# A change to a kernel

A Trainium2 kernel in raw Bass. Each change is traced through the code before it is run; then its result is given, and at the end why.

## The inputs

The reference program's inputs, by name, type and shape:

~~~text
x: float32 [1250, 1024]
src: int32 [40000]
dst: int32 [40000]
L0_gnn_W1: float32 [1024, 1500]
L0_gnn_b1: float32 [1500]
L0_gnn_W2: float32 [1500, 1024]
L0_gnn_b2: float32 [1024]
L0_ffn_W: float32 [1024, 1024]
L0_ffn_Wp: float32 [256, 1024]
L0_ffn_bp: float32 [256]
L0_ffn_sim: float32 [256, 4]
L0_ffn_temp: float32 [1]
L0_ffn_Wd0: float32 [1, 1024]
L0_ffn_Wu0: float32 [1024, 1]
L0_ffn_Wd1: float32 [2, 1024]
L0_ffn_Wu1: float32 [1024, 2]
L0_ffn_Wd2: float32 [4, 1024]
L0_ffn_Wu2: float32 [1024, 4]
L0_ffn_Wd3: float32 [8, 1024]
L0_ffn_Wu3: float32 [1024, 8]
~~~

## The kernel

This version passes the check below. Parts that the changes do not touch are left out, as marked.

~~~python
from contextlib import ExitStack
from math import sqrt
import numpy as np
import concourse.bass as bass
from concourse import mybir
ALU = mybir.AluOpType
ACT = mybir.ActivationFunctionType
F32 = mybir.dt.float32
F16 = mybir.dt.float16
I32 = mybir.dt.int32
AX_X = mybir.AxisListType.X
P = 128
N = 1250
D = 1024
MID = 1500
E = 40000
PROJ = 256
RANKS = (1, 2, 4, 8)
NEXP = len(RANKS)
R = sum(RANKS)
PD = PROJ + R
CLAMP_MAX = float(np.log(1.0 / 0.01))
NT = -(-N // P)
FT = D // P
MT = -(-MID // P)
W = 32
NWIN = NT * P // W
WPT = P // W
KEYS = NT * W
NCH = -(-E // P)
CG = -(-NCH // P)
CROWS = CG * P
DSPLIT = [(0, 417), (417, 417), (834, 416)]
MIDP = MT * P
HALF = MIDP // 2
GP = 96
X_SCALE = 1024.0
T1_SCALE = 8.0
KG = 4
KRING = 16
SRING = 32
SLOTS = MT + 1
def rows(t, n):
    return min(P, n - t * P)
def window_slots():
    out = []
    for w in range(NWIN):
        u0, u1 = (min(1.0, sqrt(v * W / N)) for v in (w, w + 1))
        p = u1 - u0
        out.append(int(E * p + 5 * sqrt(E * p * (1 - p)) + P - 2) // P + 1)
    return out
WSLOTS = window_slots()
WFIRST = [sum(WSLOTS[:w]) for w in range(NWIN + 1)]
NSLOT = WFIRST[NWIN]
assert NSLOT <= 512
NG = -(-NSLOT // KG)
NBLK = -(-NSLOT // P)
REST_WINS = [w for w in range(NWIN) if P * WSLOTS[w] + 1 > 2048]
REST_TILES = 1 + max(REST_WINS) // WPT
assert REST_WINS == list(range(WPT * REST_TILES))
FSLOT = 24
NF = -(-NSLOT // FSLOT)
AHEAD = 5
def feature_pieces(i):
    out, c, end = [], i * FSLOT, min((i + 1) * FSLOT, NSLOT)
    while c < end:
        n = min(end - c, P - c % P)
        out.append((c // P, c % P, n, (c - i * FSLOT) * P))
        c += n
    return out
def by_group(pairs):
    out = {NG: []}
    for group, item in pairs:
        out.setdefault(min(group, NG), []).append(item)
    return out
def tile_ends(tiles, later):
    return [(WFIRST[WPT * g + WPT + (g < REST_TILES)] // KG + later, g) for g in tiles]
ACT_STATS = 6
STATS_AT = by_group((2 + 6 * t, t) for t in range(ACT_STATS))
BN_AT = by_group((6 + 8 * (t - ACT_STATS), t) for t in range(ACT_STATS, NT))
STATS_END = 36
POOL_LO = 7
BATCHES = ((0, 2), (2, 4), (4, 6), (6, 8), (8, 9), (9, 10))
DEG_AT = by_group(tile_ends(range(NT), 3))
OUT_AT = by_group(tile_ends(range(NT), 4))
VAL_AT, HI_AT = (by_group((max(STATS_END + 8, group) + 2 * (g - b0), g) for b0, b1 in BATCHES for g in range(b0, b1)
                          for group, _ in tile_ends([b1 - 1], later)) for later in (11, 10))
SQ_A = 6
SQ_GROUPS = [44 + 8 * i for i in range(SQ_A)]
SQ_AT = by_group((group, i) for i, group in enumerate(SQ_GROUPS))
LOAD_AT = {}
for i, group in enumerate(SQ_GROUPS):
    LOAD_AT.setdefault(min(NF - 1, group // (FSLOT // KG) + 2), []).append(i + 2)
SQ1_AT = {0: range(SQ_A, SQ_A + 3), 1: range(SQ_A + 3, SQ_A + 7), 2: range(SQ_A + 7, 2 * FT)}
W1_AT = {f: range(*v) for f, v in {3: (0, 2), 4: (2, 5), 5: (5, 9), 6: (9, 12), 7: (12, 16)}.items()}
W2_AT = {7: (0, 1, 2), 8: (3, 4, 5), 9: (6, 7, 8), 10: (9, 10), 11: (11,)}
def build(nc, x, src_rows, dst_rows, ranges, line, member, W1, b1, W2, b2, WT, WpdT, bp, simT, temp, WuT, out):
    with ExitStack() as ctx:
        def sb(name, shape, dt):
            return ctx.enter_context(nc.sbuf_tensor(name, shape, dt))
        def sem(name):
            return ctx.enter_context(nc.semaphore(name))
# ... lines 103 to 107 left out
            def __init__(self, arena, size):
                self.arena, self.at, self.size = arena, 0, size
            def take(self, n, dt=F16):
                words = n * (2 if dt != F16 else 1)
                v = self.arena[:, self.at:self.at + words]
                self.at += words
                assert self.at <= self.size, (self.at, self.size)
                return v if dt == F16 else v.bitcast(dt)
# ... lines 116 to 180 left out
        ones = sb("ones", [P, P], F32)
# ... lines 182 to 189 left out
        flag_i = sb("flag_i", [1, 2], I32)
        cols = sb("cols", [P, 176], F32)
        used_cols = [0]
        def col(n):
            used_cols[0] += n
            assert used_cols[0] <= 176
            return cols[:, used_cols[0] - n:used_cols[0]]
        cmin, cmax, bcol, badc = col(CG), col(CG), col(2), col(2)
        xsum, xss, nmean, rstd = col(NT), col(NT), col(NT), col(NT)
        isd, xscale, xbias = col(NT), col(NT), col(NT)
        degv, ntmp, minus_half = col(NT), col(5), col(NT)
        eps_c, bigc, temp_c, tempe = col(1), col(2), col(1), col(1)
        b1c, b1s = col(MT), col(MT)
        small = sb("small", [P, 320], F32)
        used_small = [0]
        def sm(n):
            used_small[0] += n
            assert used_small[0] <= 320
            return small[:, used_small[0] - n:used_small[0]]
# ... lines 209 to 214 left out
        stats, mv, lnr = sm(12), sm(2), sm(4)
        W1_, B1_, T1_, W2_, H_, PD_, WW_, WU_ = range(8)
        Z_, G_ = B1_, T1_
        C_H, C_P, C_B, C_L = range(4)
# ... lines 219 to 222 left out
        bank = [ctx.enter_context(nc.psum_tensor(f"bank{i}", [P, 512], F32)) for i in range(8)]
        rest_dram = nc.dram_tensor("adj_rest_dram", (P, NT * NT * P), F16, kind="Internal").ap()
        S = {}
        class Sems:
            def __getitem__(self, name):
                if name not in S:
                    S[name] = sem(name)
                return S[name]
        S_ = Sems()
# ... lines 232 to 236 left out
        class Link:
            def __init__(self, eng, s):
                self.eng, self.s, self.n = eng, S_[s], 0
            def __call__(self, ins):
                self.n += 1
                ins.then_inc(self.s, 1)
                self.eng.wait_ge(self.s, self.n)
        loads = [("sq", "W1", k, h * HALF, HALF) for k in range(FT) for h in range(2)]
        loads += [("split", "W1", k, h * HALF, HALF) for k in range(FT) for h in range(2)]
# ... lines 246 to 254 left out
        for kind, *_ in loads:
            squares.append(squares[-1] + (kind == "sq"))
        def stage_freed(eng, i):
            if loads[i][0] == "sq":
                eng.wait_ge(S_["stage_sq"], squares[i + 1])
            else:
                eng.wait_ge(S_["stage_lo"], i + 1 - squares[i + 1])
        def places(a, k, c0):
            if a == "W1":
                v = arena3[:, :].rearrange("p (s h k n) -> p s h k n", s=SLOTS, h=2, k=FT)
                q = slice(1 + c0 // P, 1 + (c0 + HALF) // P)
                return v[:, q, 0, k, :], v[:, q, 1, k, :], W1_
            if a == "W2":
                return w2_slot[k][:, 0, :], w2_slot[k][:, 1, :], W2_
            if a == "Wpd":
                return wpd_hi[:, k, :], wpd_lo[:, k, :], PD_
            return w_hi[:, k, :], w_lo[:, k, :], WW_
        NCONST = 12
        block = ctx.enter_context(nc.Block())
        @block.sync
        def _(sp):
            sp.dma_start(dst_i[:], dst_rows.rearrange("(j p) e -> p j e", p=P)).then_inc(S_["edges_in"], 16)
            sp.dma_start(src_i[:], src_rows.rearrange("(j p) e -> p j e", p=P)).then_inc(S_["edges_in"], 16)
            sp.dma_start(rng_sb[0:NWIN, :], ranges).then_inc(S_["ranges_in"], 16)
# ... lines 279 to 283 left out
            def load(i):
                kind, a, k, c0, n = loads[i]
                if i >= 2:
                    stage_freed(sp, i - 2)
                m = rows(k, nrows[a])
                sp.dma_start(stage[0:m, i % 2, 0:n], dram[a][k * P:k * P + m, c0:c0 + n])\
                    .then_inc(stage_in[i % 2], 16)
# ... lines 291 to 318 left out
        def _(gp):
# ... lines 320 to 326 left out
            for o, pattern, base, mult in ((win_edge[:], [[W, 2]], 0, W), (chunk_row[:], [[P, CG]], 0, 1),
                                           (chunk_up, [[1, CROWS]], 1, 0), (chunk_down, [[-1, CROWS]], CROWS, 0),
                                           (iota16[:], [[1, KEYS]], 0, 0), (win_key[:], [[KEYS, NWIN]], 0, 0)):
                gp.iota(o, pattern, base=base, channel_multiplier=mult,
                        allow_small_or_imprecise_dtypes=True).then_inc(S_["consts"], 1)
            for o, v in ((zero16[:], 0.0), (ones16[:], 1.0), (ones[:], 1.0)):
                gp.memset(o, v).then_inc(S_["consts"], 1)
            gp.wait_ge(S_["cleared"], 6)
            gp.dma_start(b1c, b1).then_inc(S_["b1_in"], 16)
            gp.memset(feat_rows, 1.0).then_inc(S_["feat_ones"], 1)
            gp.wait_ge(S_["feat_ones"], 1)
            def source_lo(g):
                m = rows(g, N)
                gp.wait_ge(S_["xhi_made"], g + 1)
                gp.tensor_tensor(xs_lo[0:m, g, :], x_raw[0:m, g, :], xs_hi[0:m, g, :], ALU.subtract)\
                    .then_inc(S_["xlo_made"], 1)
            glink = Link(gp, "link_g")
            def invert_root(square, out, tmp):
                glink(gp.tensor_tensor(out, square, minus_half[:, 0:square.shape[1]], ALU.pow))
                glink(gp.tensor_tensor(tmp, out, out, ALU.mult))
                glink(gp.tensor_tensor(tmp, tmp, square, ALU.mult))
                glink(gp.tensor_scalar(tmp, tmp, -0.5, 1.5, ALU.mult, ALU.add))
                glink(gp.tensor_tensor(out, out, tmp, ALU.mult))
            def invert_std():
                gp.wait_ge(S_["x_ss"], ACT_STATS)
                gp.wait_ge(S_["bn_made"], NT - ACT_STATS)
                glink(gp.tensor_scalar(xss, xss, 1.0 / D, 1e-5, ALU.mult, ALU.add))
                invert_root(xss, rstd, xsum)
            def factors(b):
                c = slice(*BATCHES[b])
                gp.wait_ge(S_["degree_out"], c.stop)
                glink(gp.tensor_scalar(degv[:, c], degv[:, c], 1.0, None, ALU.max))
                invert_root(degv[:, c], isd[:, c], ntmp[:, 0:c.stop - c.start])
                glink(gp.tensor_tensor(xscale[:, c], isd[:, c], rstd[:, c], ALU.mult))
                glink(gp.tensor_scalar(xscale[:, c], xscale[:, c], X_SCALE, None, ALU.mult))
                gp.tensor_tensor(xbias[:, c], xscale[:, c], nmean[:, c], ALU.mult).then_inc(S_["factors_made"], 1)
            def sources():
                invert_std()
                lo = 0
                for b, (first, _) in enumerate(BATCHES):
                    factors(b)
                    while lo < min(first - 1, POOL_LO):
                        source_lo(lo)
                        lo += 1
                for g in range(lo, POOL_LO):
                    source_lo(g)
            rest_f32 = adj_rest.rearrange("p t d -> p (t d)").bitcast(F32)
            gp.memset(rest_f32, 0.0).then_inc(S_["rest_zero"], 1)
            gp.wait_ge(S_["flag_set"], 1)
            bad = gp.value_load(flag_i[0:1, 0:1], min_val=0, max_val=2 * NWIN)
            with gp.If(bad == 0):
                sources()
                gp.wait_ge(S_["rest_made"], len(REST_WINS))
            with gp.Else():
                gp.wait_ge(S_["rest_made"], NWIN)
# ... lines 382 to 390 left out
            for t in range(NT):
                m = rows(t, N)
                gp.wait_ge(xr_in[t], 16)
                gp.tensor_tensor(x2[0:m, t, :], x2[0:m, t, :], row_bc[0:m, 0:D], ALU.add).then_inc(S_["x2_b"], 1)
            gp.wait_ge(S_["x2_b"], NT)
            gp.dma_start(sim_bc[:], simT.partition_broadcast(P)).then_inc(S_["sim_in"], 16)
# ... lines 397 to 411 left out
        def _(dve):
            V = nc.vector
            link = Link(dve, "link_v")
            for o, v in ((cols[:], 0.0), (small[:], 0.0), (gate[:], 0.0), (start16, 1.0)):
                V.memset(o, v).then_inc(S_["cleared"], 1)
            dve.wait_ge(S_["cleared"], 4)
            V.memset(eps_c, 1e-5).then_inc(S_["cleared"], 1)
            V.memset(minus_half, -0.5).then_inc(S_["cleared"], 1)
            dve.wait_ge(S_["edges_in"], 32)
            V.tensor_reduce(cmin, dst_i, AX_X, ALU.min)
# ... lines 422 to 441 left out
            dve.wait_ge(S_["flag_sum"], 1)
            V.tensor_copy(flag_i[0:1, 0:1], bank[7][0:1, 0:1]).then_inc(S_["flag_set"], 1)
            dve.wait_ge(S_["sources_cut"], 1)
            V.tensor_scalar(src_low, sq_i, 15, None, ALU.bitwise_and).then_inc(S_["sources_cut"], 1)
# ... lines 446 to 453 left out
            V.tensor_scalar(up_i, src_i, P.bit_length() - 1, None, ALU.logical_shift_right)
            link(V.tensor_scalar(dst_i, dst_i, W - 1, None, ALU.bitwise_and))
            V.scalar_tensor_tensor(keys[:, 0], up_i, float(W), dst_i, ALU.mult, ALU.add).then_inc(S_["keys_ready"], 1)
            dve.wait_ge(S_["flag_set"], 1)
            def x_val(g):
                m = rows(g, N)
                dve.wait_ge(S_["factors_made"], 1 + [g < b1 for _, b1 in BATCHES].index(True))
                V.tensor_scalar(x_raw[0:m, g, :], x_raw[0:m, g, :], xscale[0:m, g:g + 1], xbias[0:m, g:g + 1],
                                ALU.mult, ALU.add).then_inc(S_["xval_made"], 1)
            def invert_root(root, square, out, tmp, link):
                link(V.reciprocal(out, root))
                link(V.tensor_tensor(tmp, out, out, ALU.mult))
                link(V.tensor_tensor(tmp, tmp, square, ALU.mult))
                link(V.tensor_scalar(tmp, tmp, -0.5, 1.5, ALU.mult, ALU.add))
                link(V.tensor_tensor(out, out, tmp, ALU.mult))
            def source_lo(g):
                m = rows(g, N)
                dve.wait_ge(S_["xhi_made"], g + 1)
                V.tensor_tensor(xs_lo[0:m, g, :], x_raw[0:m, g, :], xs_hi[0:m, g, :], ALU.subtract)\
                    .then_inc(S_["xlo_made_v"], 1)
            def x_stats(t, link):
                m = rows(t, N)
                dve.wait_ge(x_in[t], 16)
                for j in range(2):
                    ins = V.bn_stats(stats[0:m, 6 * j:6 * j + 6], x_raw[0:m, t, j * 512:(j + 1) * 512])
                link(ins)
                link(V.bn_aggr(mv[0:m, :], stats[0:m, :].rearrange("p (a b) -> p a b", a=2)))
                V.tensor_scalar(nmean[0:m, t:t + 1], mv[0:m, 0:1], -1.0, None, ALU.mult)
                V.tensor_scalar(xss[0:m, t:t + 1], mv[0:m, 1:2], float(D), None, ALU.mult).then_inc(S_["bn_made"], 1)
            def short_path():
                link = Link(dve, "link_fast")
                dve.wait_ge(S_["turned"], 1)
                V.tensor_copy(key_col[:, 0:NSLOT], bank[4][:, 0:NSLOT]).then_inc(S_["turned_used"], 1)
                dve.wait_ge(S_["turned_used"], 1)
                for w in range(NWIN):
                    for n in range(WFIRST[w], WFIRST[w + 1]):
                        if n % KG == 0:
                            for t in BN_AT.get(n // KG, ()):
                                x_stats(t, link)
                            for g in VAL_AT.get(n // KG, ()):
                                x_val(g)
                        if n % KG == 0 and n >= KRING:
                            dve.wait_ge(S_["key_used"], (n - KRING) // KG + 1)
                        ins = V.tensor_scalar(key_hot[:, n % KRING, :], iota16[:], float(KEYS * w),
                                              key_col[:, n:n + 1], ALU.add, ALU.is_equal)
                        if n % KG == KG - 1 or n == NSLOT - 1:
                            ins.then_inc(S_["key_made"], 1)
                for g in VAL_AT[NG]:
                    x_val(g)
                for g in range(POOL_LO, NT):
                    source_lo(g)
            def long_path():
                link = Link(dve, "link_slow")
                for i, c in enumerate((key_col, src_col)):
                    dve.wait_ge(S_["turned"], i + 1)
                    V.tensor_copy(c[:, 0:CROWS], bank[4 + i][:, 0:CROWS]).then_inc(S_["turned_used"], 1)
                dve.wait_ge(S_["turned_used"], 2)
                with dve.Fori(0, NWIN) as w:
                    with dve.Fori(0, NCH) as c:
                        dve.wait_ge(S_["slow_used"], w * NCH + c + 1)
                        V.tensor_scalar(src_hot[:, 0, :], iota16[:, 0:P], src_col[:, bass.ds(c, 1)], None, ALU.is_equal)
                        V.tensor_scalar(key_hot[:, 0, :], iota16[:], win_key[:, bass.ds(w, 1)],
                                        key_col[:, bass.ds(c, 1)], ALU.add, ALU.is_equal)\
                            .then_inc(S_["slow_made"], 1)
                for t in range(ACT_STATS, NT):
                    x_stats(t, link)
                for g in range(NT):
                    x_val(g)
                for g in range(POOL_LO, NT):
                    source_lo(g)
            bad = dve.value_load(flag_i[0:1, 0:1], min_val=0, max_val=2 * NWIN)
            with dve.If(bad == 0):
                short_path()
            with dve.Else():
                long_path()
            link(V.tensor_scalar(xss, degv, 2048.0, None, ALU.is_gt))
            V.tensor_reduce(bigc[:, 0:1], xss, AX_X, ALU.max).then_inc(S_["big_col"], 1)
            for j in range(3):
                if j == 2:
                    dve.wait_ge(S_["bcast_made"], 1)
                for i in range(4 * j, min(4 * j + 4, NT)):
                    ins = V.tensor_scalar(val[:, j % 2, (i % 4) * P:(i % 4 + 1) * P], ident[:], isd[:, i:i + 1],
                                          None, ALU.mult)
                ins.then_inc(S_["diag_made"], 1)
                if j == 0:
                    dve.wait_ge(S_["big_sum"], 1)
                    V.tensor_copy(flag_i[0:1, 1:2], bank[6][0:1, 0:1]).then_inc(S_["big_set"], 1)
            def pow2(cs, link):
                link(V.tensor_scalar(bound[:, cs], bound[:, cs], 1e-30, None, ALU.max))
                link(V.tensor_scalar(ipw.bitcast(I32)[:, cs], bound.bitcast(I32)[:, cs], 0x7F800000, None,
                                     ALU.bitwise_and))
                link(V.tensor_scalar(pw.bitcast(I32)[:, cs], ipw.bitcast(I32)[:, cs], -1.0, float(268 << 23),
                                     ALU.mult, ALU.add))
                link(V.tensor_scalar(ipw.bitcast(I32)[:, cs], ipw.bitcast(I32)[:, cs], float(-(14 << 23)), None,
                                     ALU.add))
            def split_lo(i):
                kind, a, k, c0, n = loads[i]
                m = rows(k, nrows[a])
                dve.wait_ge(S_["stage_hi"], i + 1 - squares[i + 1])
                hi, lo, p = places(a, k, c0)
                src = stage[0:m, i % 2, 0:n]
                if a == "W1":
                    src = src.rearrange("p (s n) -> p s n", n=P)
                V.scalar_tensor_tensor(lo[0:m], src, pw[0:m, p:p + 1], hi[0:m], ALU.mult, ALU.subtract)\
                    .then_inc(S_["stage_lo"], 1)
            def norms_ready(n):
                dve.wait_ge(S_["norm_done"], n)
            def t1_val(i):
                f, (n0, n) = i // 3, DSPLIT[i % 3]
                if i % 3 == 0:
                    dve.wait_ge(S_["t1_mm"], f + 1)
                if i == 0:
                    dve.wait_ge(S_["bcast_used"], 3)
                if i >= 2:
                    dve.wait_ge(S_["t1_lo"], i - 1)
                V.tensor_tensor(val[:, i % 2, 0:n], bank[3 * (f % 2) + i % 3][:, 0:n], row_bc[:, n0:n0 + n], ALU.mult)\
                    .then_inc(S_["t1_val"], 1)
            def t1_lo(i):
                f, (n0, n) = i // 3, DSPLIT[i % 3]
                dve.wait_ge(S_["t1_hi"], i + 1)
                V.tensor_tensor(t1T[1][:, f, n0:n0 + n], val[:, i % 2, 0:n], t1T[0][:, f, n0:n0 + n], ALU.subtract)\
                    .then_inc(S_["t1_lo"], 1)
# ... lines 576 to 619 left out
            link(V.tensor_tensor(coef[:, 6:7], coef[:, 6:7], pw[:, zc], ALU.mult))
            V.tensor_scalar(zcoef, isd, coef[:, 6:7], None, ALU.mult).then_inc(S_["z_coef"], 1)
            link(V.tensor_scalar(ocoef, isd, ipw[:, zc], None, ALU.mult))
            for t in range(NT):
# ... lines 624 to 637 left out
            def x2_tile(t):
# ... lines 639 to 647 left out
                dve.wait_ge(S_["x2_done"], t + 1)
                for j in range(2):
                    ins = V.bn_stats(stats[0:m, 6 * j:6 * j + 6], x2[0:m, t, j * 512:(j + 1) * 512])
                link(ins)
                V.bn_aggr(mv[0:m, :], stats[0:m, :].rearrange("p (a b) -> p a b", a=2)).then_inc(S_["ln_var"], 1)
                dve.wait_ge(S_["ln_std"], t + 1)
                link(V.tensor_scalar(mv[0:m, 1:2], mv[0:m, 1:2], 1e-5, None, ALU.add))
                invert_root(lnr[0:m, 0:1], mv[0:m, 1:2], lnr[0:m, 1:2], ntmp[0:m, 0:1], link)
                link(V.tensor_scalar(lnr[0:m, 2:3], lnr[0:m, 1:2], X_SCALE, None, ALU.mult))
                V.scalar_tensor_tensor(lnr[0:m, 3:4], mv[0:m, 0:1], -1.0, lnr[0:m, 2:3], ALU.mult, ALU.mult)\
                    .then_inc(S_["ln_coef"], 1)
            def yT_lo_tile(t):
                m = rows(t, N)
                for j in range(2):
                    dve.wait_ge(S_["yt_hi"], 2 * t + j + 1)
                    V.tensor_tensor(yT_lo[:, 4 * j:4 * j + 4, t * P:t * P + m],
                                    bank[6 + j][:, :].rearrange("p (k d) -> p k d", k=4)[:, :, 0:m],
                                    yT_hi[:, 4 * j:4 * j + 4, t * P:t * P + m], ALU.subtract)\
                        .then_inc(S_["yt_lo"], 1)
# ... lines 667 to 683 left out
            def sim_products(t):
                m = rows(t, N)
                dve.wait_ge(S_["p_val"], t + 1)
                for e in range(NEXP):
                    V.tensor_tensor_reduce(out=scratch[0:m, :], in0=pr[0:m, t, :], in1=sim_bc[0:m, e, :],
                                           scale=1.0, scalar=0.0, op0=ALU.mult, op1=ALU.add,
                                           accum_out=dots[0:m, t, e:e + 1]).then_inc(S_["dots_made"], 1)
                    dve.wait_ge(S_["dots_made"], NEXP * t + e + 1)
# ... lines 692 to 694 left out
            for t in range(NT):
# ... lines 696 to 701 left out
                V.scalar_tensor_tensor(pr[0:m, t, :], b[0:m, 0:PROJ], coef[0:m, C_P:C_P + 1], bp_bc[0:m, :],
                                       ALU.mult, ALU.add).then_inc(S_["p_val"], 1)
                V.tensor_scalar(down[0:m, t, :], b[0:m, PROJ:PD], coef[0:m, C_P:C_P + 1], None, ALU.mult)\
                    .then_inc(S_["p_used"], 1)
# ... lines 706 to 711 left out
            def each(v):
                return v.unsqueeze(2).to_broadcast([P, NT, NEXP])
# ... lines 714 to 754 left out
            for t in range(NT):
# ... lines 756 to 760 left out
                for j in range(2):
                    V.scalar_tensor_tensor(res[t % 2][0:m, j * 512:(j + 1) * 512], bank[q + j][0:m, :],
                                           coef[0:m, C_B:C_B + 1], x2[0:m, t, j * 512:(j + 1) * 512],
                                           ALU.mult, ALU.add).then_inc(S_["res_half"], 1)
                dve.wait_ge(S_["res_half"], 2 * t + 2)
                dve.wait_ge(S_["l_mm"], t + 1)
# ... lines 767 to 772 left out
        def _(act):
            A = nc.scalar.activation
            link = Link(act, "link_a")
            last_note = [None]
            def note_free():
                if last_note[0]:
                    act.wait_ge(S_[last_note[0][0]], last_note[0][1])
            def noted(name, value):
                last_note[0] = (name, value)
            def x_stats(t, link):
                m = rows(t, N)
                act.wait_ge(x_in[t], 16)
                if t == 0:
                    act.wait_ge(S_["cleared"], 6)
                note_free()
                link(A(junk[0:m, :], x_raw[0:m, t, :], ACT.Copy, accum_out=xsum[0:m, t:t + 1]))
                link(A(nmean[0:m, t:t + 1], xsum[0:m, t:t + 1], ACT.Copy, scale=-1.0 / D))
                A(junk[0:m, :], x_raw[0:m, t, :], ACT.Square, bias=nmean[0:m, t:t + 1],
                  accum_out=xss[0:m, t:t + 1]).then_inc(S_["x_ss"], 1)
                noted("x_ss", t + 1)
            def square(i):
                kind, a, k, c0, n = loads[i]
                m = rows(k, nrows[a])
                ss = {"W1": w1_ss, "W2": w2_ss, "W": w_ss, "Wpd": wpd_ss}[a]
                q = 2 * k + c0 // HALF if a == "W1" else k
                act.wait_ge(stage_in[i % 2], 16 * (i // 2 + 1))
                note_free()
                A(junk[0:m, 0:n], stage[0:m, i % 2, 0:n], ACT.Square, accum_out=ss[0:m, q:q + 1])\
                    .then_inc(S_["stage_sq"], 1)
                noted("stage_sq", squares[i + 1])
            def add_up(q, v):
                note_free()
                last_note[0] = None
                return A(junk[:, 0:v.shape[1]], v, ACT.Copy, accum_out=sums[:, q:q + 1])
            def norm(n, q0, q1):
                act.wait_ge(S_["norm_sum"], n)
                A(norms[:, q0:q1], bank[7][:, 0:q1 - q0], ACT.Sqrt).then_inc(S_["norm_done"], 1)
            def split_hi(i):
                kind, a, k, c0, n = loads[i]
                m = rows(k, nrows[a])
                act.wait_ge(stage_in[i % 2], 16 * (i // 2 + 1))
                hi, lo, p = places(a, k, c0)
                src = stage[0:m, i % 2, 0:n]
                if a == "W1":
                    src = src.rearrange("p (s n) -> p s n", n=P)
                A(hi[0:m], src, ACT.Copy, scale=pw[0:m, p:p + 1]).then_inc(S_["stage_hi"], 1)
            def degree_out(g):
                act.wait_ge(S_["deg_done"], g + 1)
                A(degv[:, g:g + 1], bank[7][:, g:g + 1], ACT.Copy).then_inc(S_["degree_out"], 1)
            def source_hi(g):
                m = rows(g, N)
                act.wait_ge(S_["xval_made"], g + 1)
                A(xs_hi[0:m, g, :], x_raw[0:m, g, :], ACT.Copy).then_inc(S_["xhi_made"], 1)
            def take(w, j=None):
                act.wait_ge(S_["win_done"], w + 1)
                b = bank[w % WPT if j is None else j]
                A(adj[:, :, bass.ds(w * W, W)], b[:, 0:KEYS].rearrange("p (t d) -> p t d", t=NT), ACT.Copy)\
                    .then_inc(S_["adj_made"], 1)
            def take_rest(w, j=None):
                act.wait_ge(S_["sub_done"], w + 1)
                b = bank[w % WPT if j is None else j]
                A(adj_rest[:, :, bass.ds(w * W, W)], b[:, 0:KEYS].rearrange("p (t d) -> p t d", t=NT), ACT.Copy)\
                    .then_inc(S_["rest_made"], 1)
            act.wait_ge(S_["sources_cut"], 1)
            A(feat[:, :, 2, :], low_i, ACT.Copy).then_inc(S_["feat_made"], 1)
            act.wait_ge(S_["sources_cut"], 2)
            A(feat[:, :, 1, :], src_low, ACT.Copy).then_inc(S_["feat_made"], 1)
            act.wait_ge(S_["dst_cut"], 1)
            A(keys[:, 1], win_i, ACT.Copy, scale=float(KEYS)).then_inc(S_["keys_ready"], 1)
            act.wait_ge(S_["flag_set"], 1)
# ... lines 843 to 845 left out
                def source_hots(g):
                    n = min(KG, NSLOT - KG * g)
                    if g * KG >= SRING:
                        act.wait_ge(S_["key_used"], g - SRING // KG + 1)
                    act.wait_ge(S_["score_made"], g + 1)
                    q = KG * g % SRING
                    A(src_hot[:, q:q + n, :].rearrange("p s n -> p (s n)"), bank[5 + g % 2][:, 0:n * P], ACT.Relu)\
                        .then_inc(S_["src_made"], 1)
# ... lines 854 to 1001 left out
            def yT_hi_tile(t):
                m = rows(t, N)
                for j in range(2):
                    act.wait_ge(S_["yt_mm"], 2 * t + j + 1)
                    A(yT_hi[:, 4 * j:4 * j + 4, t * P:t * P + m],
                      bank[6 + j][:, :].rearrange("p (k d) -> p k d", k=4)[:, :, 0:m], ACT.Copy)\
                        .then_inc(S_["yt_hi"], 1)
            npd = [i for i, l in enumerate(loads) if l[0] == "split" and l[1] == "Wpd"]
            for t in range(NT):
                m = rows(t, N)
                act.wait_ge(S_["ln_var"], t + 1)
                A(lnr[0:m, 0:1], mv[0:m, 1:2], ACT.Sqrt, bias=eps_c[0:m, :]).then_inc(S_["ln_std"], 1)
                act.wait_ge(S_["ln_coef"], t + 1)
                if t == 0:
# ... lines 1016 to 1018 left out
                A(val[0:m, :, :].rearrange("p a b -> p (a b)"), x2[0:m, t, :], ACT.Identity, bias=lnr[0:m, 3:4],
                  scale=lnr[0:m, 2:3]).then_inc(S_["y_made"], 1)
                if t >= 1:
                    yT_hi_tile(t - 1)
# ... lines 1023 to 1025 left out
                if t == 4:
# ... lines 1027 to 1030 left out
                    last_note[0] = None
                    A(simr, simss, ACT.Sqrt).then_inc(S_["sim_norm"], 1)
            yT_hi_tile(NT - 1)
            nw = [i for i, l in enumerate(loads) if l[0] == "split" and l[1] == "W"]
# ... lines 1035 to 1051 left out
            act.wait_ge(S_["p_sq"], NT)
            A(pnorm, pss, ACT.Sqrt).then_inc(S_["p_norm"], 1)
            A(tempe, tempv, ACT.Exp).then_inc(S_["temp_exp"], 1)
            act.wait_ge(S_["exp_in"], 1)
# ... lines 1056 to 1058 left out
        def _(pe):
            T = nc.tensor
# ... lines 1061 to 1069 left out
            T.matmul(bank[4][:, 0:NSLOT], start16[0:NWIN + 1, 0:1].to_broadcast([NWIN + 1, P]),
                     member_sb[0:NWIN + 1, :], start=True, stop=True).then_inc(S_["slot_rows"], 1)
            pe.wait_ge(S_["range_cols"], 1)
            T.matmul(bank[7][0:1, 0:1], badc[0:NWIN, 0:1], ones[0:NWIN, 0:1], start=True, stop=True)\
                .then_inc(S_["flag_sum"], 1)
            def close_window(j, t):
                T.matmul(bank[j][:, bass.ds(t * W, W)], ident16[:], ident16[:, j * W:(j + 1) * W],
                         start=False, stop=True, skip_group_check=True).then_inc(S_["win_done"], 1)
            def open_window(j):
                T.matmul(bank[j][:, 0:W], ident16[:], zero16[:], start=True, stop=False, skip_group_check=True)
            def subtract(w, j):
                pe.wait_ge(S_["adj_made"], w + 1)
                T.matmul(bank[j][:, 0:KEYS], minus16[:], adj[:, :, bass.ds(w * W, W)], start=False, stop=True,
                         skip_group_check=True).then_inc(S_["sub_done"], 1)
            def degrees(g, parts):
                if len(parts) == 2:
                    pe.wait_ge(S_["rest_made"], WPT * (g + 1))
                else:
                    pe.wait_ge(S_["adj_made"], WPT * (g + 1))
                if g:
                    pe.wait_ge(S_["degree_out"], g)
                for i, a in enumerate(parts):
                    for t in range(NT):
                        ins = T.matmul(bank[7][:, g:g + 1], a[:, t, g * P:(g + 1) * P], ones16[:, 0:1],
                                       start=(i == 0 and t == 0), stop=(i == len(parts) - 1 and t == NT - 1))
                ins.then_inc(S_["deg_done"], 1)
            pe.wait_ge(S_["flag_set"], 1)
            bad = pe.value_load(flag_i[0:1, 0:1], min_val=0, max_val=2 * NWIN)
            with pe.If(bad == 0):
                def gather_features(b):
                    m = rows(b, NSLOT)
                    for j in range(CG):
                        ins = T.matmul(bank[b][0:m, 0:3 * P], pick_slot[:, j, b * P:b * P + m],
                                       feat[:, j].rearrange("p k e -> p (k e)"), start=(j == 0), stop=(j == CG - 1))
                    ins.then_inc(S_["feat_mm"], 1)
# ... lines 1105 to 1157 left out
                pe.wait_ge(S_["adj_made"], NWIN)
                pe.wait_ge(S_["rest_made"], len(REST_WINS))
            with pe.Else():
                pe.wait_ge(S_["feat_made"], 3)
# ... lines 1162 to 1170 left out
                def slow_windows(g):
                    for j in range(WPT):
                        w = WPT * g + j
                        open_window(j)
                        with pe.Fori(0, NCH) as c:
                            pe.wait_ge(S_["slow_made"], w * NCH + c + 1)
                            T.matmul(bank[j][:, 0:KEYS], src_hot[:, 0, :], key_hot[:, 0, :], start=False, stop=True,
                                     skip_group_check=True).then_inc(S_["slow_used"], 1)
                        close_window(j, g)
                        subtract(w, j)
# ... lines 1181 to 1187 left out
            def norm_mm(n, q0, q1):
                pe.wait_ge(S_["norm_in"], n)
                if n == 1:
                    pe.wait_ge(S_["bcast_used"], 3)
                else:
                    pe.wait_ge(S_["norm_done"], n - 1)
                T.matmul(bank[7][:, 0:q1 - q0], ones[:], sums[:, q0:q1], start=True, stop=True)\
                    .then_inc(S_["norm_sum"], 1)
            def t1_group(f, t, last=False):
                m = rows(t, N)
                for p, xp in enumerate((xs_hi, xs_lo)):
                    for j, (n0, n) in enumerate(DSPLIT):
                        ins = T.matmul(bank[3 * (f % 2) + j][:, 0:n], xp[0:m, t, f * P:(f + 1) * P],
                                       adj[0:m, t, n0:n0 + n], start=(t == 0 and p == 0), stop=(last and p == 1),
                                       skip_group_check=True)
                return ins
            def t1_rest(f):
                with pe.If(big > 0):
                    for t in range(NT):
                        m = rows(t, N)
                        for xp in (xs_hi, xs_lo):
                            for j, (n0, n) in enumerate(DSPLIT):
                                T.matmul(bank[3 * (f % 2) + j][:, 0:n], xp[0:m, t, f * P:(f + 1) * P],
                                         adj_rest[0:m, t, n0:n0 + n], start=False, stop=False, skip_group_check=True)
            big = None
            for f in range(FT):
                if f >= 2:
                    pe.wait_ge(S_["t1_val"], 3 * (f - 1))
                for t in range(NT):
                    if f == 0:
                        if t < POOL_LO:
                            pe.wait_ge(S_["xlo_made"], t + 1)
                        else:
                            pe.wait_ge(S_["xlo_made_v"], t + 1 - POOL_LO)
                    if t == NT - 1:
                        if f == 0:
                            pe.wait_ge(S_["big_col"], 1)
                            T.matmul(bank[6][0:1, 0:1], bigc[:, 0:1], ones[:, 0:1], start=True, stop=True)\
                                .then_inc(S_["big_sum"], 1)
                            pe.wait_ge(S_["big_set"], 1)
                            big = pe.value_load(flag_i[0:1, 1:2], min_val=0, max_val=P)
                        t1_rest(f)
                    ins = t1_group(f, t, t == NT - 1)
                ins.then_inc(S_["t1_mm"], 1)
                if f == 0:
# ... lines 1233 to 1263 left out
            for t in range(NT):
# ... lines 1265 to 1269 left out
                for k in range(MT):
                    K = rows(k, MID)
# ... lines 1272 to 1297 left out
            def conv2(t, s, a, first, last):
                m, K = rows(t, N), rows(s, N)
                for p in range(2):
                    for j in range(2):
                        ins = T.matmul(bank[2 * ((t + 1) % 3) + j][0:m, :], a[0:K, s, t * P:t * P + m],
                                       z[p][0:K, s, j * 512:(j + 1) * 512], start=(first and p == 0),
                                       stop=(last and p == 1), skip_group_check=True)
                return ins
# ... lines 1306 to 1322 left out
            def project(t):
                m = rows(t, N)
                b = bank[(t + 4) % 6]
                pe.wait_ge(S_["x2_done"], min(NT, 8 + t // 2))
                if t >= 6:
                    pe.wait_ge(S_["p_used"], t - 5)
                pe.wait_ge(S_["yt_lo"], 2 * t + 2)
                for k in range(FT):
                    for q, (yp, wp) in enumerate(((yT_hi, wpd_hi), (yT_hi, wpd_lo), (yT_lo, wpd_hi))):
                        ins = T.matmul(b[0:m, 0:PD], yp[:, k, t * P:t * P + m], wp[:, k, :],
                                       start=(k == 0 and q == 0), stop=(k == FT - 1 and q == 2))
                ins.then_inc(S_["p_mm"], 1)
# ... lines 1335 to 1355 left out
            def low_rank(t):
                m = rows(t, N)
                q0 = 4 * ((t + 1) % 2)
                if t >= 2:
                    pe.wait_ge(S_["res_made"], t - 1)
                for j in range(2):
                    ins = T.matmul(bank[q0 + 2 + j][0:m, :], gT[0:GP, t, 0:m], wu[0:GP, j * 512:(j + 1) * 512],
                                   start=True, stop=True)
                ins.then_inc(S_["l_mm"], 1)
# ... lines 1365 to 1381 left out
def square_line():
    l = np.arange(P)
    out = np.zeros((P, P), np.float16)
    out[0], out[1], out[2], out[3], out[4] = -1, -1, 2 * l, -(l * l // 16 * 16), 1 - l * l % 16
    return out
def slot_members():
    out = np.zeros((NWIN + 1, NSLOT), np.float16)
    for w in range(NWIN):
        out[w, WFIRST[w]:WFIRST[w + 1]] = 1
        out[NWIN, WFIRST[w]:WFIRST[w + 1]] = np.arange(WSLOTS[w])
    return out
def kernel(**inputs):
# ... lines 1394 to 1399 left out
    b1 = np.zeros(MIDP, np.float32)
# ... lines 1401 to 1416 left out
    args = [nc.dram_tensor("in_" + k, v.shape, mybir.dt.from_np(v.dtype), kind="ExternalInput").ap()
            for k, v in arrays.items()]
    o = nc.dram_tensor("out", (N, D), F32, kind="ExternalOutput").ap()
# ... lines 1420 to 1423 left out
~~~

## The check

Each version is built for the chip and then run in the instruction-level simulator with its race detector on. The run must end, and the outputs must be finite and agree with the reference within bounds. A version can fail by a data race, a semaphore race, a deadlock, NaN or inf, wrong values, a read of memory that it has not written, or a refusal by the build. The simulator fills memory that was never written with NaN and refuses most reads of bytes that still belong to an earlier tile. The race detector takes semaphore waits and drains, with what follows from them, as order. Queue order serves between TensorE's matmuls and transposes, except in the row-tile case below; on another engine it does not order a compute instruction's write after an earlier compute instruction's read, whatever the distance. It also counts as data races, when nothing orders them, two engines on one PSUM bank and 32-partition quadrant, reads included; two matmuls from different row tiles of one tiling mode into one bank and quadrant; and two Pool instructions in which different Q7 cores both read or both write the same 16 partitions, the cores being counted from each operand's start partition. A wait on an engine's compute instruction covers its earlier compute instructions. Most reads of SBUF or PSUM bytes last written under another tensor's name are refused, padding included.

## Change 1, to the kernel above

~~~diff
--- before.py
+++ after.py
@@ -80,7 +80,8 @@
 BN_AT = by_group((6 + 8 * (t - ACT_STATS), t) for t in range(ACT_STATS, NT))
 STATS_END = 36
 POOL_LO = 7
-BATCHES = ((0, 2), (2, 4), (4, 6), (6, 8), (8, 9), (9, 10))
+BATCHES = ((0, 2), (2, 4), (4, 6), (6, 8))
+LAST = 8
 DEG_AT = by_group(tile_ends(range(NT), 3))
 OUT_AT = by_group(tile_ends(range(NT), 4))
 VAL_AT, HI_AT = (by_group((max(STATS_END + 8, group) + 2 * (g - b0), g) for b0, b1 in BATCHES for g in range(b0, b1)
@@ -197,7 +198,7 @@
         cmin, cmax, bcol, badc = col(CG), col(CG), col(2), col(2)
         xsum, xss, nmean, rstd = col(NT), col(NT), col(NT), col(NT)
         isd, xscale, xbias = col(NT), col(NT), col(NT)
-        degv, ntmp, minus_half = col(NT), col(5), col(NT)
+        degv, ntmp, minus_half, last_root, warm = col(NT), col(5), col(NT), col(NT - LAST), col(1)
         eps_c, bigc, temp_c, tempe = col(1), col(2), col(1), col(1)
         b1c, b1s = col(MT), col(MT)
         small = sb("small", [P, 320], F32)
@@ -269,6 +270,24 @@
             if a == "Wpd":
                 return wpd_hi[:, k, :], wpd_lo[:, k, :], PD_
             return w_hi[:, k, :], w_lo[:, k, :], WW_
+        def invert_root(eng, link, square, out, tmp, root=None):
+            if root is None:
+                link(eng.tensor_tensor(out, square, minus_half[:, 0:square.shape[1]], ALU.pow))
+            else:
+                link(eng.reciprocal(out, root))
+            link(eng.tensor_tensor(tmp, out, out, ALU.mult))
+            link(eng.tensor_tensor(tmp, tmp, square, ALU.mult))
+            link(eng.tensor_scalar(tmp, tmp, -0.5, 1.5, ALU.mult, ALU.add))
+            link(eng.tensor_tensor(out, out, tmp, ALU.mult))
+        def factors(eng, link, g0, g1, root=None):
+            c, tmp = slice(g0, g1), ntmp[:, 2 * (g0 >= LAST):2 * (g0 >= LAST) + g1 - g0]
+            if root is not None:
+                eng.tensor_scalar(root, root, 1.0, None, ALU.max)
+            link(eng.tensor_scalar(degv[:, c], degv[:, c], 1.0, None, ALU.max))
+            invert_root(eng, link, degv[:, c], isd[:, c], tmp, root)
+            link(eng.tensor_tensor(xscale[:, c], isd[:, c], rstd[:, c], ALU.mult))
+            link(eng.tensor_scalar(xscale[:, c], xscale[:, c], X_SCALE, None, ALU.mult))
+            return eng.tensor_tensor(xbias[:, c], xscale[:, c], nmean[:, c], ALU.mult)
         NCONST = 12
         block = ctx.enter_context(nc.Block())
         @block.sync
@@ -341,30 +360,17 @@
                 gp.tensor_tensor(xs_lo[0:m, g, :], x_raw[0:m, g, :], xs_hi[0:m, g, :], ALU.subtract)\
                     .then_inc(S_["xlo_made"], 1)
             glink = Link(gp, "link_g")
-            def invert_root(square, out, tmp):
-                glink(gp.tensor_tensor(out, square, minus_half[:, 0:square.shape[1]], ALU.pow))
-                glink(gp.tensor_tensor(tmp, out, out, ALU.mult))
-                glink(gp.tensor_tensor(tmp, tmp, square, ALU.mult))
-                glink(gp.tensor_scalar(tmp, tmp, -0.5, 1.5, ALU.mult, ALU.add))
-                glink(gp.tensor_tensor(out, out, tmp, ALU.mult))
             def invert_std():
                 gp.wait_ge(S_["x_ss"], ACT_STATS)
                 gp.wait_ge(S_["bn_made"], NT - ACT_STATS)
                 glink(gp.tensor_scalar(xss, xss, 1.0 / D, 1e-5, ALU.mult, ALU.add))
-                invert_root(xss, rstd, xsum)
-            def factors(b):
-                c = slice(*BATCHES[b])
-                gp.wait_ge(S_["degree_out"], c.stop)
-                glink(gp.tensor_scalar(degv[:, c], degv[:, c], 1.0, None, ALU.max))
-                invert_root(degv[:, c], isd[:, c], ntmp[:, 0:c.stop - c.start])
-                glink(gp.tensor_tensor(xscale[:, c], isd[:, c], rstd[:, c], ALU.mult))
-                glink(gp.tensor_scalar(xscale[:, c], xscale[:, c], X_SCALE, None, ALU.mult))
-                gp.tensor_tensor(xbias[:, c], xscale[:, c], nmean[:, c], ALU.mult).then_inc(S_["factors_made"], 1)
+                invert_root(gp, glink, xss, rstd, xsum)
             def sources():
                 invert_std()
                 lo = 0
                 for b, (first, _) in enumerate(BATCHES):
-                    factors(b)
+                    gp.wait_ge(S_["degree_out"], BATCHES[b][1])
+                    factors(gp, glink, *BATCHES[b]).then_inc(S_["factors_made"], 1)
                     while lo < min(first - 1, POOL_LO):
                         source_lo(lo)
                         lo += 1
@@ -457,15 +463,10 @@
             dve.wait_ge(S_["flag_set"], 1)
             def x_val(g):
                 m = rows(g, N)
-                dve.wait_ge(S_["factors_made"], 1 + [g < b1 for _, b1 in BATCHES].index(True))
+                if g < LAST:
+                    dve.wait_ge(S_["factors_made"], 1 + [g < b1 for _, b1 in BATCHES].index(True))
                 V.tensor_scalar(x_raw[0:m, g, :], x_raw[0:m, g, :], xscale[0:m, g:g + 1], xbias[0:m, g:g + 1],
                                 ALU.mult, ALU.add).then_inc(S_["xval_made"], 1)
-            def invert_root(root, square, out, tmp, link):
-                link(V.reciprocal(out, root))
-                link(V.tensor_tensor(tmp, out, out, ALU.mult))
-                link(V.tensor_tensor(tmp, tmp, square, ALU.mult))
-                link(V.tensor_scalar(tmp, tmp, -0.5, 1.5, ALU.mult, ALU.add))
-                link(V.tensor_tensor(out, out, tmp, ALU.mult))
             def source_lo(g):
                 m = rows(g, N)
                 dve.wait_ge(S_["xhi_made"], g + 1)
@@ -500,8 +501,6 @@
                             ins.then_inc(S_["key_made"], 1)
                 for g in VAL_AT[NG]:
                     x_val(g)
-                for g in range(POOL_LO, NT):
-                    source_lo(g)
             def long_path():
                 link = Link(dve, "link_slow")
                 for i, c in enumerate((key_col, src_col)):
@@ -517,17 +516,25 @@
                             .then_inc(S_["slow_made"], 1)
                 for t in range(ACT_STATS, NT):
                     x_stats(t, link)
-                for g in range(NT):
+                for g in range(LAST):
                     x_val(g)
-                for g in range(POOL_LO, NT):
-                    source_lo(g)
             bad = dve.value_load(flag_i[0:1, 0:1], min_val=0, max_val=2 * NWIN)
             with dve.If(bad == 0):
                 short_path()
             with dve.Else():
                 long_path()
+            dve.wait_ge(S_["degree_out"], NT)
+            dve.wait_ge(S_["factors_made"], len(BATCHES))
+            link(factors(V, link, LAST, NT, last_root))
             link(V.tensor_scalar(xss, degv, 2048.0, None, ALU.is_gt))
             V.tensor_reduce(bigc[:, 0:1], xss, AX_X, ALU.max).then_inc(S_["big_col"], 1)
+            for g in range(LAST, NT):
+                x_val(g)
+            for g in range(POOL_LO, NT):
+                source_lo(g)
+                if g == POOL_LO:
+                    dve.wait_ge(S_["big_sum"], 1)
+                    V.tensor_copy(flag_i[0:1, 1:2], bank[6][0:1, 0:1]).then_inc(S_["big_set"], 1)
             for j in range(3):
                 if j == 2:
                     dve.wait_ge(S_["bcast_made"], 1)
@@ -535,9 +542,6 @@
                     ins = V.tensor_scalar(val[:, j % 2, (i % 4) * P:(i % 4 + 1) * P], ident[:], isd[:, i:i + 1],
                                           None, ALU.mult)
                 ins.then_inc(S_["diag_made"], 1)
-                if j == 0:
-                    dve.wait_ge(S_["big_sum"], 1)
-                    V.tensor_copy(flag_i[0:1, 1:2], bank[6][0:1, 0:1]).then_inc(S_["big_set"], 1)
             def pow2(cs, link):
                 link(V.tensor_scalar(bound[:, cs], bound[:, cs], 1e-30, None, ALU.max))
                 link(V.tensor_scalar(ipw.bitcast(I32)[:, cs], bound.bitcast(I32)[:, cs], 0x7F800000, None,
@@ -651,8 +655,13 @@
                 link(ins)
                 V.bn_aggr(mv[0:m, :], stats[0:m, :].rearrange("p (a b) -> p a b", a=2)).then_inc(S_["ln_var"], 1)
                 dve.wait_ge(S_["ln_std"], t + 1)
+                link(V.reciprocal(lnr[0:m, 1:2], lnr[0:m, 0:1]))
                 link(V.tensor_scalar(mv[0:m, 1:2], mv[0:m, 1:2], 1e-5, None, ALU.add))
-                invert_root(lnr[0:m, 0:1], mv[0:m, 1:2], lnr[0:m, 1:2], ntmp[0:m, 0:1], link)
+                tmp, inv = ntmp[0:m, 0:1], lnr[0:m, 1:2]
+                link(V.tensor_tensor(tmp, inv, inv, ALU.mult))
+                link(V.tensor_tensor(tmp, tmp, mv[0:m, 1:2], ALU.mult))
+                link(V.tensor_scalar(tmp, tmp, -0.5, 1.5, ALU.mult, ALU.add))
+                link(V.tensor_tensor(inv, inv, tmp, ALU.mult))
                 link(V.tensor_scalar(lnr[0:m, 2:3], lnr[0:m, 1:2], X_SCALE, None, ALU.mult))
                 V.scalar_tensor_tensor(lnr[0:m, 3:4], mv[0:m, 0:1], -1.0, lnr[0:m, 2:3], ALU.mult, ALU.mult)\
                     .then_inc(S_["ln_coef"], 1)
@@ -818,6 +827,8 @@
                 A(hi[0:m], src, ACT.Copy, scale=pw[0:m, p:p + 1]).then_inc(S_["stage_hi"], 1)
             def degree_out(g):
                 act.wait_ge(S_["deg_done"], g + 1)
+                if g >= LAST:
+                    A(last_root[:, g - LAST:g - LAST + 1], bank[7][:, g:g + 1], ACT.Sqrt)
                 A(degv[:, g:g + 1], bank[7][:, g:g + 1], ACT.Copy).then_inc(S_["degree_out"], 1)
             def source_hi(g):
                 m = rows(g, N)
@@ -833,6 +844,8 @@
                 b = bank[w % WPT if j is None else j]
                 A(adj_rest[:, :, bass.ds(w * W, W)], b[:, 0:KEYS].rearrange("p (t d) -> p t d", t=NT), ACT.Copy)\
                     .then_inc(S_["rest_made"], 1)
+            act.wait_ge(S_["cleared"], 6)
+            A(warm, eps_c, ACT.Sqrt)
             act.wait_ge(S_["sources_cut"], 1)
             A(feat[:, :, 2, :], low_i, ACT.Copy).then_inc(S_["feat_made"], 1)
             act.wait_ge(S_["sources_cut"], 2)
@@ -1219,11 +1232,12 @@
                             pe.wait_ge(S_["xlo_made"], t + 1)
                         else:
                             pe.wait_ge(S_["xlo_made_v"], t + 1 - POOL_LO)
+                    if f == 0 and t == 5:
+                        pe.wait_ge(S_["big_col"], 1)
+                        T.matmul(bank[6][0:1, 0:1], bigc[:, 0:1], ones[:, 0:1], start=True, stop=True)\
+                            .then_inc(S_["big_sum"], 1)
                     if t == NT - 1:
                         if f == 0:
-                            pe.wait_ge(S_["big_col"], 1)
-                            T.matmul(bank[6][0:1, 0:1], bigc[:, 0:1], ones[:, 0:1], start=True, stop=True)\
-                                .then_inc(S_["big_sum"], 1)
                             pe.wait_ge(S_["big_set"], 1)
                             big = pe.value_load(flag_i[0:1, 1:2], min_val=0, max_val=P)
                         t1_rest(f)
~~~

### Trace

1. Hunks in order.
- Constants: `BATCHES` loses `(8, 9)` and `(9, 10)`; `LAST = 8`. `VAL_AT` and `HI_AT` are built from it.
- `cols`: `last_root` (2 columns) and `warm` (1) are added.
- `invert_root` and `factors` become shared functions with engine, link and optional root.
- Pool: its own copies go; four batches remain.
- DVE `x_val`: no `factors_made` wait for tiles 8 and 9. The old DVE `invert_root` goes.
- DVE paths: `source_lo(7..9)` and, in the long path, `x_val(8..9)` move after the If/Else. DVE factors for 8 and 9, and an earlier `big_col`, are added there. The `big_set` copy moves to after `source_lo(7)`.
- `x2_tile`: the inversion is inlined, reciprocal first.
- ACT: a Sqrt into `last_root`, and a warm Sqrt.
- PE: the `bank[6]` flag matmul moves from t=9 to t=5 at f=0.

2. Columns. CG=3, NT=10, MT=12. Printed: 10 + 40 + 30 + (10+5+10+2+1) + 5 + 24 = 137 of 176, against 134 before. Calls to `col` in unprinted lines cannot be counted. The printed sum leaves 39.

3. First writes. `cols[:]` is memset by DVE under its own name. ACT's `A(warm, eps_c, ACT.Sqrt)` follows `act.wait_ge(S_["cleared"], 6)`. The memset of `eps_c` starts only after `cleared` 4 and is followed by `minus_half`; six increments mean both are done. `warm` is never read. ACT's later write of `last_root` also stands behind this wait, so the memset is ordered before it.

4. Is `last_root` complete when DVE reads it? For g=8 and 9 ACT runs Sqrt into column g-8, then Copy into `degv` with `.then_inc(S_["degree_out"], 1)`. DVE does `dve.wait_ge(S_["degree_out"], NT)`, value 10. A wait on an ACT instruction covers its earlier ones, so the Sqrt without an increment is covered. PSUM: PE writes column 9 of `bank[7]` only after `pe.wait_ge(S_["degree_out"], 9)`, which follows both reads of column 8. No bank 7 overlap arises here.

5. DVE factors, by hand, `factors(V, link, 8, 10, last_root)`. `tensor_scalar(root, root, 1.0, max)` has no increment; the next, on `degv`, is linked and DVE waits on it. That wait covers both, so `reciprocal(out, root)` reads finished data. `out` is `isd[:, 8:10]`, `tmp` is `ntmp[:, 2:4]`, inside 5 columns. The Pool batches use `ntmp[:, 0:2]`. Each step through `xscale` is linked, and the returned `xbias` instruction is linked by the outer call. All operands are SBUF F32 starting at partition 0, legal on DVE; the Trainium skill advises the VectorE reciprocal over the ScalarE one.

6. Inputs to those factors. `rstd[:, 8:10]` is written by Pool in `invert_std`; DVE waits `factors_made` 4, behind it. `nmean[:, 8:10]` is written by DVE without a link, but `bn_made` 4 gates Pool, and Pool's `factors_made` gates DVE, so the order closes through Pool. The write `xss = degv > 2048` could meet Pool's reading of `xss`; `factors_made` 4 again closes it. It also covers Pool's clamps of `degv[:, 0:8]` and its `isd` for the diagonals.

7. Values. A zero degree gives Sqrt 0, clamped to 1, as `degv` is. The Newton step `out*(1.5 - 0.5*out²*deg)` refines a root whose measured error is 58 ULP by the skill. No inf arises, since the root is at least 1.

8. Pool batches. first = 0, 2, 4, 6: lo stops at 0, 1, 3, 5; then tiles 5 and 6. `x_val(7)` waits 1+3=4, the last batch. No Pool batch now needs the degrees of tiles 8 or 9.

9. The flag chain. PE at f=0, t=5 has passed `xlo_made` 6, then waits `big_col`. DVE reaches `big_col` after `degree_out` 10 and `factors_made` 4, neither needing this PE loop. DVE then does `x_val(8)`, `x_val(9)`, `source_lo(7)`, and waits `big_sum`. PE passes t=5 without `xlo_made_v`, so no circle. At t=7 PE needs `xlo_made_v` 1, issued before DVE's wait. At t=8 it needs 2, after the copy. At t=9 `big_set` is 1.

10. Bank 6 at t=5. t1 for f=0 uses banks 0 to 2, so `start=True` on `bank[6]` clears nothing of theirs. ACT's last `source_hots` reads of banks 5 and 6 feed `src_made`, and the products made from those sources precede `adj_made` NWIN, which PE waits for. DVE reads after `big_sum`; PE passes `big_set` at t=9 before any later use. Moving contraction 128 and one output column are legal.

11. `x_val(8)` and `x_val(9)`: `xbias` is linked before them. The earlier `bn_stats` reads of these `x_raw` tiles are linked. `xval_made` reaches 8 in either path, then 10, so ACT's count `g + 1` keeps its order. `source_lo(7..9)` waits `xhi_made` 8, 9, 10.

12. Who makes `xhi_made` 9 and 10? `HI_AT` now holds only tiles 0 to 7, while `source_hi(8)` must still be called by ACT. Before, both 8 and 9 fell in `HI_AT[NG]`. Lines 854 to 1001 hold the callers and are not printed: if the short path takes its tail only from `HI_AT[NG]`, DVE would stop at `source_lo(8)`; if it runs out to NT, the count is met. No ACT hunk touches this. The same lines settle whether `degree_out(9)` precedes `source_hi(8)`, which is now required. This stays open and is the main doubt.

13. `x2_tile`: reciprocal reads `lnr[0:m, 0:1]` after `ln_std` t+1 and is linked. The `mv` add comes after ACT's read of `mv`, covered by that same wait. Every later step but the last, which increments `ln_coef`, is linked; `ntmp[:, 0:1]` belongs to DVE by then. The old helper's removal matters only to an unprinted caller.

14. Weighing. The riskiest printed access is DVE's read of `last_root` and of Pool's `rstd`; `degree_out` NT and `factors_made` 4 close it. Every printed order closes. The one route to failure is a hang on `xhi_made` 9, resting on unprinted ACT lines. The forecast is a pass, held with moderate confidence.

Verdict before the run: it passes the check (chance of passing: 62 in 100).

### Result

The version deadlocked.

~~~text
DeadlockException: Deadlock detected!
simulate(): machine quiescent with 36 timeline(s) still parked — deadlock:
  core 0 I-1437: parked on SemWait { wait: SyncWait { sync_type: semaphore, id: 147, ant_name: Some("xhi_made"), wait_mode: sem_ge_imm, wait_value: Some(9), wait_reg: None }, receive_overhead_ns: 7 }
  core 0 I-205: parked on SemWait { wait: SyncWait { sync_type: semaphore, id: 134, ant_name: Some("stage_sq"), wait_mode: sem_ge_imm, wait_value: Some(7), wait_reg: None }, receive_overhead_ns: 0 }
  core 0 I-3123: parked on SemWait { wait: SyncWait { sync_type: semaphore, id: 186, ant_name: Some("bcast_made"), wait_mode: sem_ge_imm, wait_value: Some(1), wait_reg: None }, receive_overhead_ns: 8 }
[cut]
~~~

## Trying a fix

Step 12 found this: `xhi_made` parked at 9 is DVE's `source_lo(8)`, since the shortened `BATCHES` drops tiles 8 and 9 from `HI_AT`. The `stage_sq` 7 and `bcast_made` waits likely follow; the message is cut. `HI_AT[NG]` must regain both; `VAL_AT` must not.

~~~diff
--- before.py
+++ after.py
@@ -87,4 +87,5 @@
 VAL_AT, HI_AT = (by_group((max(STATS_END + 8, group) + 2 * (g - b0), g) for b0, b1 in BATCHES for g in range(b0, b1)
                           for group, _ in tile_ends([b1 - 1], later)) for later in (11, 10))
+HI_AT[NG] += range(LAST, NT)
 SQ_A = 6
 SQ_GROUPS = [44 + 8 * i for i in range(SQ_A)]
~~~

Tiles 8 and 9 again stand last in `HI_AT[NG]`, so the unprinted tail likely calls `source_hi` for both, and `xhi_made` reaches 10. `x_val(8)` now needs `degree_out` 10; the old `source_hi(9)` needed it too, so `degree_out(9)` likely precedes that tail loop. An interleaved tail would hang on `xval_made` 9, and the hang may have hidden a race in the later code. No space is added. A pass is more likely than not. Chance of passing: 84 in 100.

The patched version passed the check.

The run confirms that `HI_AT[NG]` reaches ACT in time and that no race stood behind the hang; the patched version was not run on a chip. The patch cures the fault: both `source_hi` calls are issued again. It gives up no part of the change, and the only waits that it brings back are those inside the two `source_hi` calls. The order of `degree_out(9)` and the tail was a guess at left-out lines, which the pass bears out. That ACT's tail takes its calls from `HI_AT[NG]` also rested on left-out lines, and the pass bears it out too.

## Why change 1 failed

A counted wait can end only if enough increments are issued, and here each `source_hi` call makes one. The rule comes from the code. Before the change, the batches `(8, 9), (9, 10)` protected these lines by putting both tiles into `HI_AT`. A chip would hang as well: the Trainium skill's debugging page names unsatisfiable semaphore waits as a usual cause of kernel hangs. No chip run is shown.

The trace in hindsight. Step 12 reached the place but left it open: "if it runs out to NT, the count is met". That alternative could have been judged unlikely. By the step's own remark, "both 8 and 9 fell in `HI_AT[NG]`". This recounts correctly: tile 9's windows take 7 + 6 + 6 + 2 = 21 slots, under six groups of `KG = 4`, while `later` is 10. The old table thus named all ten tiles once, so a tail that also ran to `NT` would have issued tiles 8 and 9 twice in the passing kernel. What remained was a tail that ran to `NT` in place of `HI_AT[NG]`, and the unprinted lines alone could exclude it.

Step 11 listed the waits "8, 9, 10" without matching increments. Step 9 closed the flag chain, and that part holds: the `big_set` copy stands after `source_lo(7)`, before the blocked wait. But PE's later wait for `xlo_made_v` at 2 could not be met. Step 14's "Every printed order closes" was too broad. The column sum, 137 against 134, recounts correctly.

Step 12 also asked whether `degree_out(9)` precedes `source_hi(8)`. The patched version passes with that dependence in place, so the order was sound and the missing calls were the whole fault.

To carry over. When a change shortens a list from which several engines' schedules are derived, check for each engine that the work of every dropped item is either reissued there or moved elsewhere, and match each counted wait to the increments that remain. Where a caller is not printed, what the old table already contained can make a second source of the same calls unlikely.
